# A change to a kernel

A Trainium2 kernel in raw Bass. Each change is traced through the code before it is run; then its result is given, and at the end why.

## The inputs

From the reference program:

~~~python
kernel_name = 'mk_seq_preln_d4_jaxref_r8_9cc96e'
~~~

The reference program's inputs, by name, type and shape:

~~~text
L0_attn_x: float32 [1, 1024, 256]
L0_attn_qn_g: float32 [256]
L0_attn_qn_b: float32 [256]
L0_attn_kvn_g: float32 [256]
L0_attn_kvn_b: float32 [256]
L0_attn_Wq: float32 [256, 256]
L0_attn_bq: float32 [256]
L0_attn_Wkv: float32 [256, 512]
L0_attn_bkv: float32 [512]
L0_attn_Wo: float32 [256, 256]
L0_attn_bo: float32 [256]
L0_attn_ln_g: float32 [16]
L0_attn_ln_b: float32 [16]
L0_ffn_W1: float32 [1024, 256]
L0_ffn_W2: float32 [256, 1024]
L0_ffn_W3: float32 [1024, 256]
L1_attn_WQ_w: float32 [256, 256]
L1_attn_WQ_b: float32 [256]
L1_attn_WK_w: float32 [256, 256]
L1_attn_WK_b: float32 [256]
L1_attn_WV_w: float32 [256, 256]
L1_attn_WV_b: float32 [256]
L1_attn_WO_w: float32 [256, 256]
L1_attn_WO_b: float32 [256]
L1_ffn_w_gate: float32 [256, 1024]
L1_ffn_w_up: float32 [256, 1024]
L1_ffn_w_down: float32 [1024, 256]
L2_attn_W: float32 [512, 256]
L2_attn_b: float32 [512]
L2_ffn_gate_w: float32 [256, 8]
L2_ffn_w_gate_up: float32 [8, 256, 1024]
L2_ffn_w_down: float32 [8, 512, 256]
L2_ffn_shared_gate_up: float32 [256, 1024]
L2_ffn_shared_down: float32 [512, 256]
L3_attn_wq: float32 [256, 256]
L3_attn_wk: float32 [256, 256]
L3_attn_wv: float32 [256, 256]
L3_attn_wo: float32 [256, 256]
L3_ffn_w_gate_up: float32 [2048, 256]
L3_ffn_w_proj: float32 [256, 1024]
~~~

## The kernel

This version passes the check below. Parts that the changes do not touch are left out, as marked.

~~~python
from contextlib import ExitStack
import numpy as np
import concourse.bass as bass
from concourse import mybir
P = 128
N = 1024
D = 256
T = N // P
KD = D // P
H = 1024
HEADS = 16
HD = D // HEADS
# ... lines 13 to 17 left out
CH = 512
NC = N // CH
E = 8
# ... lines 21 to 26 left out
AX = mybir.AxisListType
class Chain:
    def __init__(self, eng, sem):
        self.eng, self.sem, self.n, self.base = eng, sem, 0, 0
    def step(self, ins):
        self.n += 1
        ins.then_inc(self.sem, 1)
        self.eng.wait_ge(self.sem, self.base + self.n)
# ... lines 35 to 39 left out
    steps = [(k, b, a) for k in range(KD) for b, a in (SPLIT if n == 2 else ((0, 0),))]
    return [step + (i == 0, i == len(steps) - 1) for i, step in enumerate(steps)]
def weight_parts(pool, raw, parts, ready, chain_sem):
    pool.wait_ge(*ready)
    pool.tensor_copy(parts[0][:], raw).then_inc(chain_sem, 1)
    pool.wait_ge(chain_sem, 1)
    pool.tensor_tensor(parts[1][:], raw, parts[0][:].bitcast(F32), ALU.subtract)
def sem(nc, own, name):
    own.append(nc.alloc_semaphore(name=name))
    return own[-1]
# ... lines 50 to 52 left out
        own = []
# ... lines 54 to 61 left out
def norm_stage(nc, ctx, m, tag, rotary_norm=None, parts=False, side_work=None, loads=(), ident_ready=None,
               scales_ready=None, second_half=None, keep=None):
# ... lines 64 to 70 left out
        def sb(name, shape, dt=F32):
            return tmp.enter_context(nc.sbuf_tensor(tag + name, shape, dt))
        xn = sb("xn", [P, T, D]) if keep is None else keep
# ... lines 74 to 80 left out
        ps = tmp.enter_context(nc.psum_tensor(tag + "ps", [P, 8, CH], F32))
        block = tmp.enter_context(nc.Block())
        PAIRS = T // 2
# ... lines 84 to 179 left out
        def _(sp):
            for dst, src, s in loads:
                sp.dma_start(dst, src, allow_slow_non_contiguous=True).then_inc(s, 16)
        if side_work is not None:
            @block.gpsimd
            def _(pool):
                side_work(pool)
# ... lines 187 to 204 left out
    mm, z_s, table, turned, centred, squared, var_s, std_s, norm_s, vec, first = (sem(nc, own, "rot" + x) for x in names)
# ... lines 206 to 209 left out
        def sb(name, shape, dt=F32):
            return tmp.enter_context(nc.sbuf_tensor("rot" + name, shape, dt))
        raw = sb("raw", [P, T, NH2, HD])
# ... lines 213 to 217 left out
        ps = tmp.enter_context(nc.psum_tensor("rotps", [P, T, CH], F32))
        block = tmp.enter_context(nc.Block())
# ... lines 220 to 225 left out
        def wide(a, c):
            return stat(a, c).unsqueeze(2).to_broadcast([P, CT * NH2, HD])
# ... lines 228 to 233 left out
        def _(pe):
            pe.wait_ge(*w_ready)
            for t in range(T):
                for part, x in enumerate((xq, xk)):
                    for k in range(KD):
                        ins = pe.matmul(ps[:, t, part * D:part * D + D], x[:, k, t * P:t * P + P],
                                        w[:, k, part * D:part * D + D], start=(k == 0), stop=(k == KD - 1))
                ins.then_inc(mm, 1)
# ... lines 242 to 293 left out
        def _(pool):
            pool.wait_ge(table, 4)
            for c in range(1, CHUNKS):
                pool.wait_ge(z_s, c + 1)
                pool.tensor_tensor(pairs(cross, c, 0), pairs(raw, c, 1), table_of(sn, c, 0), ALU.mult).then_inc(turned, 1)
                pool.tensor_tensor(pairs(cross, c, 1), pairs(raw, c, 0), table_of(sn, c, 1), ALU.mult).then_inc(turned, 1)
                pool.tensor_tensor(chunk(z, c), chunk(raw, c), table_of(cc, c), ALU.mult).then_inc(turned, 1)
        @block.scalar
        def _(act):
            for i in range(CHUNKS + 1):
                if i < CHUNKS:
                    act.wait_ge(centred, i + 1)
                    act.activation(heads(cross, i), heads(z, i), ACT.Square).then_inc(squared, 1)
                if i > 0:
                    act.wait_ge(var_s, i)
                    act.activation(stat(sd, i - 1), stat(var, i - 1), ACT.Sqrt, bias=m.eps5[:], scale=1.0 / HD)\
                       .then_inc(std_s, 1)
# ... lines 311 to 313 left out
        src = m.scratch[w, part, g * GH * HD:(g + 1) * GH * HD, :].rearrange("(h d) n -> d h n", d=HD)
# ... lines 315 to 317 left out
def split_stage(nc, own, m, tag, v_all, xs, ws, v_bias, w_ready, bias, scale=None, z=None):
    names = ("_full", "_whole", "_high", "_rest", "_mid", "_low", "_v_full")
    full, whole_s, high, rest_s, mid, low, v_full = (sem(nc, own, tag + x) for x in names)
    UNITS = [(f, w, c) for f in range(KD) for w in range(2) for c in range(NC)]
    with ExitStack() as tmp:
        parts = m.parts.rearrange("p (w f i n) -> p w f i n", w=2, f=KD, i=3)
        whole, rest = (tmp.enter_context(nc.sbuf_tensor(tag + n, [P, 2, CH], F32)) for n in ("whole", "rest"))
        ps = tmp.enter_context(nc.psum_tensor(tag + "ps", [P, len(UNITS), CH], F32))
        block = tmp.enter_context(nc.Block())
# ... lines 327 to 376 left out
        def _(pool):
            for u in range(len(UNITS)):
                pool.wait_ge(mid, u + 1)
                pool.tensor_tensor(part(u, 2), rest[:, u % 2, :], part(u, 1), ALU.subtract).then_inc(low, 1)
        @block.sync
        def _(sp):
            def write(n):
                f, w = n // 2, n % 2
                sp.wait_ge(low, (n + 1) * NC)
                dst = m.scratch[w, :, f * P:f * P + P, :].rearrange("i p n -> p i n")
# ... lines 387 to 402 left out
def interleave(lead=1.05):
# ... lines 404 to 411 left out
        last = max(u for u in range(NEXP) if PER_HEAD * (j + 1) - 1 in chunks[u])
# ... lines 413 to 416 left out
def attention_stage(nc, ctx, m, tag, v_all, oT):
# ... lines 418 to 426 left out
    with ExitStack() as tmp:
        def sb(name, shape, dt=F32):
            return tmp.enter_context(nc.sbuf_tensor(tag + name, shape, dt))
        def pb(name, shape, dt=F32):
            return tmp.enter_context(nc.psum_tensor(tag + name, shape, dt))
        probs = sb("probs", [P, NP, CH])
        vg = sb("vg", [P, T, GH, 32])
        mx = sb("mx", [P, T, 2])
# ... lines 435 to 441 left out
        block = tmp.enter_context(nc.Block())
# ... lines 443 to 446 left out
        def _(pe):
# ... lines 448 to 466 left out
            def scores(g, u, first, last):
# ... lines 468 to 473 left out
                elif not (first and u < TB):
                    behind = TB if u < TB else banks
# ... lines 476 to 557 left out
        def _(pool):
            for g in range(GROUPS):
                for kt in range(T):
                    if g > 0:
                        pool.wait_ge(pv_done, (g - 1) * NST + STEPS.index((NC - 1, kt)) + 1)
                    pool.tensor_copy(vg[:, kt, :, :], v_all[:, g, kt, :, :]).then_inc(v_ready, 1)
# ... lines 564 to 589 left out
        def _(sp):
            for n in range(2, 4):
                sp.wait_ge(m.written[n], 16)
            for g in range(1, GROUPS):
                sp.wait_ge(m.stacked, g * STACK_SIGNALS)
                for w in range(2):
                    read_stack(sp, m, g, w)
@stage
def out_stage(nc, ctx, m, tag, w, w_ready, bias, oT=None, att=None, turned=None):
    names = ("_tr1", "_norm", "_tr2", "_aT", "_mm", "_res", "_rz", "_had_mm", "_had_b", "_had_v", "_biased")
    tr1, norm, tr2, aT_s, mm, res, rzs, had_mm, had_b, had_v, biased = (sem(nc, ctx, tag + x) for x in names)
    with ExitStack() as tmp:
        def sb(name, shape, dt=F32):
            return tmp.enter_context(nc.sbuf_tensor(tag + name, shape, dt))
# ... lines 604 to 612 left out
        block = tmp.enter_context(nc.Block())
        @block.tensor
        def _(pe):
            def first(t):
# ... lines 617 to 654 left out
        def _(act):
            if turned is not None:
                for i in range(4):
                    act.wait_ge(had_mm, i + 1)
                    act.activation(b1[:, 2 * i:2 * i + 2, :], ps_h[:, i % 2], ACT.Copy, scale=1.0 / 32).then_inc(had_b, 1)
            for t in range(T):
                act.wait_ge(tr2, t + 1)
                if t >= 2:
                    act.wait_ge(mm, t - 1)
                act.activation(aT[:, t % 2, :], ps2[:, t % 2, 0:D], ACT.Copy).then_inc(aT_s, 1)
        @block.vector
        def _(dve):
            def normalise(t):
# ... lines 668 to 671 left out
                dve.reciprocal(rz[:, t % 2, :, :], heads[:, :, HD:HD + 1]).then_inc(rzs, 1)
                dve.wait_ge(rzs, t + 1)
                dve.tensor_tensor(a_tm[:, t % 2, :].rearrange("p (h d) -> p h d", d=HD), heads[:, :, 0:HD],
                                  rz[:, t % 2, :, :].to_broadcast([P, HEADS, HD]), ALU.mult).then_inc(norm, 1)
# ... lines 676 to 682 left out
            def butterflies(level):
# ... lines 684 to 691 left out
                dve.tensor_tensor(bv[:, :, 1, :], av[:, :, 0, :], av[:, :, 1, :], ALU.subtract).then_inc(had_v, 1)
            for i in range(T + 2):
                if i < T and att is None:
                    normalise(i)
                if turned is not None and i in (2, 4, 6):
                    butterflies(i // 2 - 1)
                if i >= 2:
# ... lines 699 to 740 stand in the diff
        ids_f = sb("ids_f", [P, NB])
        ids_i = sb("ids_i", [P, NB], mybir.dt.int32)
        slot_f = sb("slot_f", [P, 2, T])
# ... lines 744 to 751 stand in the diff
        index = m.index.unsqueeze(1).to_broadcast([P, T, E])
        @block.tensor
# ... lines 754 to 769 stand in the diff
                    ins = pe.matmul(ps_count, m.all_ones[:], sel[:, t, :], start=(t == 0), stop=(t == T - 1))
                pe.matmul(ps_rank, m.before[:], sel[:], start=True, stop=False, skip_group_check=True)
                for t in range(T - 1):
# ... lines 773 to 775 left out
                ins.then_inc(ranks, 1)
            def gate_up(u):
                kind, a, f = UNITS[u]
                if kind == "block":
                    pe.wait_ge(xe, a + 1)
                    if a == 0:
                        pe.wait_ge(*raws_ready)
# ... lines 783 to 794 left out
            def turn_x(b):
                pe.wait_ge(got[b % XS], 16 * (b // XS + 1))
                if b >= 1:
                    pe.wait_ge(xe, b)
                for k in range(KD):
                    ins = pe.transpose(ps[:, 7, k * BS:k * BS + BS], x_in[:, b % XS, k * P:k * P + P], m.ident[:])
                ins.then_inc(xt, 1)
            def turn_h(u):
# ... lines 803 to 815 stand in the diff
                    pe.wait_ge(ye, b)
                for f in range(FT):
                    w = dn_raw[:, bass.ds(expert[b], 1), f, :].rearrange("p a n -> p (a n)")
                    ins = pe.matmul(ps[:, 6, 0:D], hT[:, b % 2, f, :], w, start=(f == 0), stop=(f == FT - 1))
                ins.then_inc(yd, 1)
# ... lines 821 to 834 stand in the diff
            for u, (kind, a, f) in enumerate(UNITS):
                if u == B0:
                    pe.wait_ge(ids, 1)
                    for b in range(NB):
                        expert[b] = pe.value_load(ids_i[0:1, b:b + 1], min_val=0, max_val=E - 1)
# ... lines 840 to 915 stand in the diff
                                         m.steps[:, 0:T].unsqueeze(1).to_broadcast([P, E, T]), ALU.is_gt))
# ... lines 917 to 925 stand in the diff
                                         ends[:].unsqueeze(1).to_broadcast([P, NB, E]), ALU.is_ge))
# ... lines 927 to 933 stand in the diff
                ins.then_inc(added, 1)
# ... lines 935 to 1001 stand in the diff
    names = ("_gu", "_sg", "_h", "_hp", "_down", "_added", "_sq", "_acc", "_sum", "_rms", "_inv", "_hi", "_whi", "_wlo")
    gu, sgs, hs, hp, down, added, sqs, acc_s, sum_s, rms, inv, hi, whi, wlo = (sem(nc, ctx, tag + x) for x in names)
    U = NC * ft
    W = ft * P
    TC = CH // P
# ... lines 1007 to 1010 left out
    with ExitStack() as tmp:
        def sb(name, shape, dt=F32):
            return tmp.enter_context(nc.sbuf_tensor(tag + name, shape, dt))
# ... lines 1014 to 1024 left out
        block = tmp.enter_context(nc.Block())
# ... lines 1026 to 1136 left out
        def _(dve):
# ... lines 1138 to 1145 left out
            def add(base, p, c):
# ... lines 1147 to 1151 left out
                for t in range(TC):
                    xt = m.x[:, c * TC + t, :]
# ... lines 1154 to 1201 left out
            def _(pool):
                for n in range(U):
                    pool.wait_ge(sqs, n + 1)
                    to = acc[:, n // ft, :]
                    if n % ft == 0:
                        ins = pool.tensor_copy(to, sq[:, n % 2, :])
                    else:
                        pool.wait_ge(acc_s, n)
                        ins = pool.tensor_tensor(to, to, sq[:, n % 2, :], ALU.add)
                    ins.then_inc(acc_s, 1)
        if loads is not None:
            @block.sync
            def _(sp):
                loads(sp, wlo)
        if out is not None:
            @block.sync
            def _(sp):
                for c in range(NC):
                    sp.wait_ge(added, c + 1)
                    dst = out[0][c * CH:c * CH + CH, :].rearrange("(t p) d -> p t d", p=P)
                    sp.dma_start(dst, m.x[:, c * TC:(c + 1) * TC, :]).then_inc(out[1], 16)
                sp.wait_ge(out[1], 16 * NC)
        if side_work is not None:
            @block.gpsimd
            def _(pool):
                side_work(pool)
@stage
def sparse_ffn_stage(nc, ctx, m, tag, raw, parts, ready):
    names = ("_gu", "_sg", "_h", "_cast", "_keep", "_down", "_added", "_abs", "_cmp", "_cnt", "_whi", "_wlo", "_sel")
    gu, sgs, hs, cast, keep, down, added, abss, cmps, cnt_s, whi, wlo, sel = (sem(nc, ctx, tag + x) for x in names)
    TC = CH // P
    NB = H // P // 4
    NU = NC * NB
    with ExitStack() as tmp:
        def sb(name, shape, dt=F32):
            return tmp.enter_context(nc.sbuf_tensor(tag + name, shape, dt))
# ... lines 1238 to 1246 left out
        block = tmp.enter_context(nc.Block())
        PAIRS = {(0, 1): 0, (0, 2): 1, (1, 2): 3, (0, 3): 2, (1, 3): 4, (2, 3): 5}
# ... lines 1249 to 1319 left out
        def _(dve):
# ... lines 1321 to 1327 left out
            def add(c):
                dve.wait_ge(down, (c + 1) * NB)
                for t in range(TC):
                    xt = m.x[:, c * TC + t, :]
# ... lines 1332 to 1339 left out
            def count(b):
                dve.wait_ge(cmps, b + 1)
                steps = (((0, x(0, 1), x(0, 2), ALU.add), (1, x(1, 2), x(1, 3), ALU.add),
# ... lines 1343 to 1350 left out
            def select_one(b, j):
                op, v = ((ALU.is_ge, 2.0), (ALU.is_gt, 0.0), (ALU.is_gt, -1.0), (ALU.is_lt, 2.0))[j]
                dve.wait_ge(cnt_s, 8 * b + 4 + j + 1)
                dve.scalar_tensor_tensor(out=h[:, b % 2, j, :], in0=cnt[:, j, :], scalar=v,
                                         in1=h[:, b % 2, j, :], op0=op, op1=ALU.mult).then_inc(sel, 1)
            def low_one(b, j):
                dve.wait_ge(cast, 4 * b + j + 1)
                dve.tensor_tensor(hpart[:, 1, j, :], h[:, b % 2, j, :], hpart[:, 0, j, :].bitcast(F32),
                                  ALU.subtract).then_inc(keep, 1)
# ... lines 1360 to 1367 left out
            for b in range(NU):
                for j, work in enumerate((compare, count, select, low_part)):
                    n = b * 4 + j
                    dve.wait_ge(sgs, n + 1)
                    if j == 0 and b >= 2:
                        dve.wait_ge(keep, 4 * b - 4)
                    dve.tensor_tensor(h[:, b % 2, j, :], sg[:, n % 2, :], ps_u[:, n % 2, :], ALU.mult).then_inc(hs, 1)
# ... lines 1375 to 1382 left out
            for j in range(5):
                if j < 4:
                    select_one(NU - 1, j)
                if j > 0:
# ... lines 1387 to 1393 stand in the diff
        hid = tmp.enter_context(nc.sbuf_tensor("rec_hid", [P, KD, N], F32))
        ps = tmp.enter_context(nc.psum_tensor("rec_ps", [P, 8, CH], F32))
        block = tmp.enter_context(nc.Block())
        ORDER = [(f, c) for f in (0, 2, 1, 3) for c in range(NC)]
# ... lines 1398 to 1412 left out
                        ins.then_inc(tr, 1)
        @block.scalar
        def _(act):
            for n, (f, c) in enumerate(ORDER):
# ... lines 1417 to 1422 stand in the diff
                dve.wait_ge(ga, 4 * k + 4)
                dve.tensor_tensor_scan(hid[:, k, :], gv[:, k, :], gv[:, 2 + k, :], 0.0, ALU.mult, ALU.add)\
                   .then_inc(sc, 1)
            for k in range(KD):
                for half in range(2):
                    dve.wait_ge(tr, 2 * k + half + 1)
                    xt = m.x[:, 4 * half:4 * half + 4, k * P:k * P + P]
                    dve.tensor_tensor(xt, ps[:, 2 * k + half, :].rearrange("p (t d) -> p t d", t=4), xt, ALU.add)
@stage
def single_key_stage(nc, own, m, w, w_ready, att, blocks):
    names = ("mm", "ready", "chain", "ex", "used", "turned", "copied", "k_copied")
    mm, ready, chain, ex, used, turned, copied, k_copied = (sem(nc, own, "one_" + x) for x in names)
    RING = 3
    with ExitStack() as tmp:
        def sb(name, shape):
            return tmp.enter_context(nc.sbuf_tensor("one_" + name, shape, F32))
        s, mx, pr = (sb(n, [P, T, HEADS]) for n in ("s", "mx", "pr"))
        ps = tmp.enter_context(nc.psum_tensor("one_qkv", [P, RING, 2, CH], F32))
        ps_b = tmp.enter_context(nc.psum_tensor("one_blocks", [P, 2, N], BF16))
        block = tmp.enter_context(nc.Block())
        def bank(n):
            dst = blocks[n][1]
# ... lines 1445 to 1451 left out
        def _(pe):
            pe.wait_ge(*w_ready)
            for t in range(T):
                if t >= RING:
                    pe.wait_ge(used, t - RING + 1)
# ... lines 1457 to 1505 left out
class Ternary:
    G = 64
    def __init__(self, nc, stack, ctx, raw, w, ready):
        self.raw, self.w, self.ready = raw, w, ready
        self.size = TERN // PIECES
        self.done = ctx.enter_context(nc.semaphore("tern_done"))
        NG = self.size // self.G
        def sb(name, shape, dt):
            return stack.enter_context(nc.sbuf_tensor(name, shape, dt))
        self.a, self.b = (sb(n, [P, NG, self.G], BF16) for n in ("tern_a", "tern_b"))
        self.total, self.limit = (sb(n, [P, NG, 1], F32) for n in ("tern_total", "tern_limit"))
        self.scale = sb("tern_scale", [P, NG, 1], BF16)
    def step(self, dve, piece, n):
        NG, G = self.size // self.G, self.G
        groups = lambda t: t[:, piece * self.size:(piece + 1) * self.size].rearrange("p (g e) -> p g e", e=G)
        wide = lambda v: v[:].to_broadcast([P, NG, G])
        bits = lambda t: t.bitcast(mybir.dt.uint16)
        w = groups(self.w)
        before = piece * (TERN_STEPS + 1) + n
# ... lines 1525 to 1532 left out
        elif n == 2:
            after(0)
            dve.tensor_scalar(self.scale[:], self.total[:], 1.0 / G, 1e-8, ALU.mult, ALU.max).then_inc(self.done, 1)
            dve.scalar_tensor_tensor(out=self.a[:], in0=w, scalar=-1.0, in1=w, op0=ALU.mult, op1=ALU.max)
            after(1)
            dve.tensor_scalar(self.limit[:], self.scale[:], 257.0 / 512.0, None, ALU.mult).then_inc(self.done, 1)
        elif n == 3:
            after(1)
            dve.tensor_tensor(self.b[:], self.a[:], wide(self.limit), ALU.is_gt).then_inc(self.done, 1)
        elif n == 4:
            after(1)
            dve.tensor_tensor(self.a[:], self.b[:], wide(self.scale), ALU.mult).then_inc(self.done, 1)
# ... lines 1545 to 1548 left out
        elif n == 6:
            after(1)
            dve.tensor_tensor(self.a[:], self.b[:], w, ALU.subtract).then_inc(self.done, 1)
# ... lines 1552 to 1554 left out
def build(nc, ap, out):
    with ExitStack() as ctx:
        m = Mem()
        def sb(name, shape, dt=F32, stack=ctx):
            return stack.enter_context(nc.sbuf_tensor(name, shape, dt))
        m.x = sb("x", [P, T, D])
        m.ident = sb("ident", [P, P])
        m.identb = sb("identb", [P, P], BF16)
        m.above = sb("above", [P, P], BF16)
        m.had = sb("had", [P, P])
        m.ones = sb("ones", [P, 1])
        m.eps5 = sb("eps5", [P, 1])
# ... lines 1567 to 1572 stand in the diff
        s = {n: ctx.enter_context(nc.semaphore("load_" + n)) for n in
             ("x", "x_rest", "consts", "l0", "wa0", "a", "l1", "wa1", "a1", "wa2", "b", "zeroed", "experts", "wa3", "raw", "out")}
        made = {n: ctx.enter_context(nc.semaphore("made_" + n)) for n in ("wp1", "wp2")}
        m.consts_ready = (s["consts"], 16 * 5)
        rows = lambda a: a.rearrange("(k p) n -> p k n", p=P)
        wide = lambda a: a.partition_broadcast(P)
        column = lambda a: a.rearrange("(k p) -> p k", p=P)
        I = H // 2
        def on(name, loads):
            return [(dst, src, s[name]) for dst, src in loads]
        def attn_weights(dst, ws):
            return [(dst[:, :, i * D:i * D + D], rows(ap[w])) for i, w in enumerate(ws)]
        def ffn_buffers(stack, tag, width, raw=True, parts=2):
# ... lines 1586 to 1599 left out
        def stack_buffers(stack, layer):
            m.stacks = [sb(n + layer, [P, GROUPS, GH, N], BF16, stack=stack) for n in ("qs", "ks")]
            m.parts = sb("parts" + layer, [P, 2 * KD * 3 * N], BF16, stack=stack)[:]
            m.scratch = nc.dram_tensor("scratch" + layer, [2, 3, D, N], BF16, kind="Internal").ap()
# ... lines 1604 to 1606 left out
        def attention(stack, layer, v_all, wa, ready, bias, turned=None):
# ... lines 1608 to 1610 left out
        with ExitStack() as ffn0:
            raw0 = tuple(sb(n, sh, stack=ffn0) for n, sh in (("raw0_gu", [P, KD, 2 * H]), ("raw0_dn", [P, H // P, D])))
            with ExitStack() as l1w:
                wa1 = sb("wa1", [P, KD, 4 * D], stack=l1w)
                with ExitStack() as l0:
# ... lines 1616 to 1623 left out
                    first = on("consts", [(m.ident[:], ap["c_ident"]), (above32[:], ap["c_above"])])
# ... lines 1625 to 1638 left out
                    with nc.Block() as block:
                        @block.sync
                        def _(sp):
                            for half, n in enumerate(("x", "x_rest")):
                                tiles = slice(half * T // 2, (half + 1) * T // 2)
                                sp.dma_start(m.x[:, tiles, :], ap["x"].rearrange("(t p) d -> p t d", p=P)[:, tiles, :])\
                                  .then_inc(s[n], 16)
                        @block.vector
                        def _(dve):
                            dve.memset(m.ones[:], 1.0)
                            dve.memset(m.ones_row[:], 1.0)
                            dve.memset(m.eps5[:], 1e-5)
                            dve.memset(m.epsf[:], float(np.finfo(np.float32).eps))
                            dve.wait_ge(s["x"], 16)
# ... lines 1653 to 1670 left out
                with ExitStack() as tmp:
                    _, parts = ffn_buffers(tmp, "f0", H, raw=False)
# ... lines 1673 to 1681 left out
                loads = on("l1", [(l1b[:, i * D:i * D + D], wide(ap["L1_attn_W%s_b" % n])) for i, n in ((2, "V"), (3, "O"))]
# ... lines 1683 to 1687 left out
                               side_work=lambda pool: pad_values(pool, v_all))
                    split_stage(nc, ctx, m, "s1", v_all, m.xp, wp1, l1b[:, 2 * D:3 * D], (s["l1"], 64), qk_bias)
                attention(l1, "1", v_all, wa1, (s["wa1"], 64), l1b[:, 3 * D:4 * D])
# ... lines 1691 to 1744 stand in the diff
            for k in range(KD):
                for r in range(0, 2 * H // P, 8):
                    blocks.append(([tern[0][:, r + i, k * P:k * P + P] for i in range(8)],
# ... lines 1748 to 1761 left out
def host_arrays(inputs):
# ... lines 1763 to 1770 left out
    for to, of in (("W1T", "L0_ffn_W1"), ("W3T", "L0_ffn_W3"), ("W2T", "L0_ffn_W2"), ("WQT", "L1_attn_WQ_w"),
                   ("WKT", "L1_attn_WK_w"), ("WVT", "L1_attn_WV_w"), ("WOT", "L1_attn_WO_w"), ("L2WT", "L2_attn_W"),
                   ("L3QT", "L3_attn_wq"), ("L3KT", "L3_attn_wk"), ("L3VT", "L3_attn_wv"), ("L3OT", "L3_attn_wo")):
# ... lines 1774 to 1778 left out
    for n in ("ln_g", "ln_b"):
        a[n + "_rows"] = np.repeat(np.tile(i["L0_attn_" + n], P // HD)[:, None], 2 * KD, axis=1)
# ... lines 1781 to 1785 left out
    freqs = np.arange(0, HD, 2, dtype=np.float32) / np.float32(HD) * np.log(np.float32(30000.0))
    ang = (np.arange(N, dtype=np.float32)[:, None] * freqs[None, :].astype(np.float32)).astype(np.float64)
    co, si = np.cos(ang), np.sin(ang)
# ... lines 1789 to 1794 stand in the diff
    import concourse.bacc as bacc
    from concourse.bass_utils import run_bass_kernel_spmd
    arrays = host_arrays(inputs)
# ... lines 1798 to 1805 left out
~~~

## The check

Each version is built for the chip and then run in the instruction-level simulator with its race detector on. The run must end, and the outputs must be finite and agree with the reference within bounds. A version can fail by a data race, a semaphore race, a deadlock, NaN or inf, wrong values, a read of memory that it has not written, or a refusal by the build. The simulator fills memory that was never written with NaN and refuses most reads of bytes that still belong to an earlier tile. The race detector takes semaphore waits and drains, with what follows from them, as order. Queue order serves between TensorE's matmuls and transposes, except in the row-tile case below; on another engine it does not order a compute instruction's write after an earlier compute instruction's read, whatever the distance. It also counts as data races, when nothing orders them, two engines on one PSUM bank and 32-partition quadrant, reads included; two matmuls from different row tiles of one tiling mode into one bank and quadrant; and two Pool instructions in which different Q7 cores both read or both write the same 16 partitions, the cores being counted from each operand's start partition. A wait on an engine's compute instruction covers its earlier compute instructions. Most reads of SBUF or PSUM bytes last written under another tensor's name are refused, padding included.

## Change 1, to the kernel above

~~~diff
--- before.py
+++ after.py
@@ -699,42 +699,43 @@
                     add(i - 2)
 BS = 128
 NB = 23
+ROW = D + 2
+DEST, WEIGHT = D, D + 1
 @stage
-def moe_stage(nc, own, m, tag, sh, raws, tern, sh_ready, raws_ready, xs, ys, zeroed):
-    names = ("_logits", "_rows", "_turned", "_ex", "_route", "_picked", "_ranks", "_slots", "_placed", "_ids",
+def moe_stage(nc, own, m, tag, sh, raws, tern, sh_ready, raws_ready, xs, ys, zeroed, tern_loads):
+    names = ("_logits", "_ex", "_route", "_picked", "_ranks", "_slots", "_copied", "_placed", "_ids",
              "_gu", "_sg", "_h", "_used", "_added", "_xt", "_xe", "_ht", "_he", "_y", "_ye", "_sums")
-    (logits, rows_s, turned, ex, route, picked, ranks, slots, placed, ids,
+    (logits, ex, route, picked, ranks, slots, copied, placed, ids,
      gu, sgs, hs, used, added, xt, xe, ht, he, yd, ye, sums) = (sem(nc, own, tag + x) for x in names)
     I = H // 2
     FT = I // P
     TC = CH // P
-    UNITS = [("shared", 0, f) for f in range(FT)] + [("block", b, 0) for b in range(NB)] + \
-            [("shared", 1, f) for f in range(FT)]
-    B0 = FT
-    B1 = FT + NB
-    XS, YS = 4, 3
+    UNITS = [("shared", c, f) for c in range(NC) for f in range(FT)] + [("block", b, 0) for b in range(NB)]
+    B0 = NC * FT
+    LAST = len(UNITS)
+    XS, YS = 8, 4
     PAIRS = T // 2
     got = [sem(nc, own, tag + "_got%d" % i) for i in range(XS)]
-    outs = [sem(nc, own, tag + "_out%d" % i) for i in range(YS)]
+    sent = [sem(nc, own, tag + "_sent%d" % i) for i in range(YS)]
     back = [sem(nc, own, tag + "_back%d" % i) for i in range(PAIRS)]
     gu_raw, dn_raw = raws
+    xn = m.xn
     with ExitStack() as tmp:
         def sb(name, shape, dt=F32):
             return tmp.enter_context(nc.sbuf_tensor(tag + name, shape, dt))
         sg = sb("sg", [P, 2, CH])
         h = sb("h", [P, 2, CH])
-        hT = sb("hT", [P, 2, FT, BS])
-        x_in = sb("x_in", [P, XS, D])
+        hT = m.xT[:, 0, :].rearrange("p (i f n) -> p i f n", i=2, f=FT)
+        x_in = sb("x_in", [P, XS, ROW])
         xT_b = sb("xT_b", [P, 2, KD, BS])
-        y = sb("y", [P, YS, D])
+        y = m.xT[:, 1, :].rearrange("p (i d) -> p i d", i=YS)
         y_back = gu_raw[:, 0:2].rearrange("p e k n -> p (e k n)").rearrange("p (i t d) -> p i t d", i=2, t=T)
-        rows = sb("rows", [E, N])
-        lg, eq, sel32 = (sb(n, [P, T, E]) for n in ("lg", "eq", "sel32"))
+        lg, eq, at = (sb(n, [P, T, E]) for n in ("lg", "eq", "at"))
         one = sb("one", [P, 2, T, E])
         where = sb("where", [P, 2, T, E])
         sel = sb("sel", [P, T, E], BF16)
         top = sb("top", [P, 2, T, 1])
-        mx, sm, ix = (sb(n, [P, T, 1]) for n in ("mx", "sm", "ix"))
+        ix, lead, odds, total = (sb(n, [P, T, 1]) for n in ("ix", "lead", "odds", "total"))
         over = sb("over", [P, E, T])
         blocks_of, ends, starts = (sb(n, [P, E]) for n in ("blocks_of", "ends", "starts"))
         past = sb("past", [P, NB, E])
@@ -744,8 +745,7 @@
         slot_i = sb("slot_i", [P, 2, T], mybir.dt.int32)
         ps = tmp.enter_context(nc.psum_tensor(tag + "ps", [P, 8, CH], F32))
         ps_o = ps[:, 4:6, :].rearrange("p b (t d) -> p (b t) d", d=D)
-        ps_rows = ps[:, 6:8, :].rearrange("p b n -> p (b n)")
-        ps_turned = ps[:, 6, 0:T * E].rearrange("p (t e) -> p t e", e=E)
+        ps_lg = ps[:, 6, 0:T * E].rearrange("p (t e) -> p t e", e=E)
         ps_rank = ps[:, 7, 0:T * E].rearrange("p (t e) -> p t e", e=E)
         ps_count = ps[:, 6, T * E:T * E + E]
         block = tmp.enter_context(nc.Block())
@@ -754,16 +754,11 @@
         def _(pe):
             def router_products():
                 pe.wait_ge(*m.gate_ready)
-                for c in range(NC):
+                for t in range(T):
                     for k in range(KD):
-                        ins = pe.matmul(ps_rows[0:E, c * CH:c * CH + CH], m.gate_w[:, k, :],
-                                        m.xT[:, k, c * CH:c * CH + CH], start=(k == 0), stop=(k == KD - 1))
+                        ins = pe.matmul(ps_lg[:, t, :], m.xT[:, k, t * P:t * P + P], m.gate_w[:, k, :],
+                                        start=(k == 0), stop=(k == KD - 1))
                 ins.then_inc(logits, 1)
-            def router_turn():
-                pe.wait_ge(rows_s, 1)
-                for t in range(T):
-                    ins = pe.transpose(ps_turned[:, t, :], rows[:, t * P:t * P + P], m.ident[0:E, 0:E])
-                ins.then_inc(turned, 1)
             def count():
                 pe.wait_ge(picked, 1)
                 for t in range(T):
@@ -803,13 +798,12 @@
                 b = UNITS[u][1]
                 pe.wait_ge(hs, u + 1)
                 if b < 2:
-                    pe.wait_ge(added, 1)
+                    pe.wait_ge(added, NC)
                 else:
                     pe.wait_ge(he, b - 1)
                 for f in range(FT):
                     ins = pe.transpose(ps[:, 4 + b % 2, f * BS:f * BS + BS], h[:, u % 2, f * P:f * P + P], m.ident[:])
                 ins.then_inc(used, 1)
-                ht_of[b] = u + 1
             def down(b):
                 pe.wait_ge(he, b + 1)
                 if b >= 1:
@@ -821,14 +815,13 @@
             def shared_down(u):
                 _, c, f = UNITS[u]
                 pe.wait_ge(hs, u + 1)
-                if c == 1 and f == 0:
-                    pe.wait_ge(he, NB)
+                if c > 0 and f == 0:
+                    pe.wait_ge(added, c)
                 for t in range(TC):
                     ins = pe.matmul(ps_o[:, t, :], h[:, u % 2, t * P:t * P + P], sh[1][:, f, :],
                                     start=(f == 0 and t % 2 == 0), stop=(f == FT - 1 and t % 2 == 1),
                                     skip_group_check=True)
                 ins.then_inc(used, 1)
-            ht_of = {}
             expert = {}
             router_products()
             pe.wait_ge(*sh_ready)
@@ -840,76 +833,70 @@
                     turn_x(0)
                 gate_up(u)
                 if u == 0:
-                    router_turn()
-                if u == 2:
                     count()
-                if B0 <= u < B1 - 1:
+                if B0 <= u < LAST - 1:
                     turn_x(a + 1)
                 if u > 0:
                     if UNITS[u - 1][0] == "shared":
                         shared_down(u - 1)
                     else:
                         turn_h(u - 1)
-                if B0 + 2 <= u < B1 + 2:
+                if u >= B0 + 2:
                     down(u - 2 - B0)
-            shared_down(len(UNITS) - 1)
+            turn_h(LAST - 1)
+            down(NB - 2)
+            down(NB - 1)
         @block.scalar
         def _(act):
-            act.wait_ge(logits, 1)
-            act.activation(rows[:], ps_rows[0:E, :], ACT.Copy).then_inc(rows_s, 1)
+            def x_part(b):
+                act.wait_ge(xt, b + 1)
+                act.activation(xT_b[:, b % 2], ps[:, 7, 0:KD * BS].rearrange("p (k n) -> p k n", k=KD), ACT.Copy)\
+                   .then_inc(xe, 1)
+            def h_part(b):
+                act.wait_ge(used, B0 + b + 1)
+                if b >= 2:
+                    act.wait_ge(yd, b - 1)
+                act.activation(hT[:, b % 2].rearrange("p f n -> p (f n)"), ps[:, 4 + b % 2, :], ACT.Copy).then_inc(he, 1)
+            act.activation(xn[:, 1, :, 0:D], xn[:, 0, :, 0:D], ACT.Copy).then_inc(copied, 1)
+            act.wait_ge(ex, 1)
+            act.activation(odds[:], lead[:], ACT.Exp).then_inc(ex, 1)
             for u, (kind, a, f) in enumerate(UNITS):
                 if u == B0:
-                    act.wait_ge(xt, 1)
-                    act.activation(xT_b[:, 0], ps[:, 7, 0:KD * BS].rearrange("p (k n) -> p k n", k=KD), ACT.Copy)\
-                       .then_inc(xe, 1)
+                    x_part(0)
                 act.wait_ge(gu, u + 1)
                 if u >= 2:
                     act.wait_ge(hs, u - 1)
                 act.activation(sg[:, u % 2, :], ps[:, u % 2, :], ACT.Silu).then_inc(sgs, 1)
-                if u == 0:
-                    act.wait_ge(ex, 1)
-                    act.activation(lg[:], lg[:], ACT.Exp).then_inc(ex, 1)
-                if B0 <= u < B1 - 1:
-                    b = a + 1
-                    act.wait_ge(xt, b + 1)
-                    act.activation(xT_b[:, b % 2], ps[:, 7, 0:KD * BS].rearrange("p (k n) -> p k n", k=KD), ACT.Copy)\
-                       .then_inc(xe, 1)
-                if B0 + 1 <= u < B1 + 1:
-                    b = u - 1 - B0
-                    act.wait_ge(used, u)
-                    if b >= 2:
-                        act.wait_ge(yd, b - 1)
-                    act.activation(hT[:, b % 2].rearrange("p f n -> p (f n)"), ps[:, 4 + b % 2, :], ACT.Copy).then_inc(he, 1)
+                if B0 <= u < LAST - 1:
+                    x_part(a + 1)
+                if u > B0:
+                    h_part(a - 1)
+            h_part(NB - 1)
         @block.vector
         def _(dve):
             c = Chain(dve, route)
             def wide(a):
                 return a[:].to_broadcast([P, T, E])
-            def probabilities():
-                dve.wait_ge(turned, 1)
-                c.step(dve.tensor_reduce(mx[:, :, 0], ps_turned, AX.X, ALU.max))
-                dve.tensor_tensor(lg[:], ps_turned, wide(mx), ALU.subtract).then_inc(ex, 1)
-            def choose(i):
+            def choose(i, rows):
                 peak, mask = top[:, i], one[:, i]
-                c.step(dve.tensor_reduce(peak[:, :, 0], lg[:], AX.X, ALU.max))
-                c.step(dve.tensor_tensor(eq[:], lg[:], peak.to_broadcast([P, T, E]), ALU.is_ge))
+                c.step(dve.tensor_reduce(peak[:, :, 0], rows, AX.X, ALU.max))
+                if i == 1:
+                    dve.tensor_tensor(lead[:], top[:, 1], top[:, 0], ALU.subtract).then_inc(ex, 1)
+                c.step(dve.tensor_tensor(eq[:], rows, peak.to_broadcast([P, T, E]), ALU.is_ge))
                 c.step(dve.tensor_tensor(eq[:], eq[:], index, ALU.mult))
                 c.step(dve.tensor_reduce(ix[:, :, 0], eq[:], AX.X, ALU.min))
                 c.step(dve.tensor_tensor(mask, index, wide(ix), ALU.is_equal))
-                if i == 0:
-                    c.step(dve.scalar_tensor_tensor(out=lg[:], in0=mask, scalar=-2.0, in1=lg[:], op0=ALU.mult, op1=ALU.add))
             def choices():
+                dve.wait_ge(logits, 1)
+                choose(0, ps_lg)
+                c.step(dve.scalar_tensor_tensor(out=lg[:], in0=one[:, 0], scalar=-3.0e38, in1=ps_lg, op0=ALU.mult, op1=ALU.add))
+                choose(1, lg[:])
+                dve.tensor_tensor(sel[:], one[:, 0], one[:, 1], ALU.add).then_inc(picked, 1)
                 dve.wait_ge(ex, 2)
-                c.step(dve.tensor_reduce(sm[:, :, 0], lg[:], AX.X, ALU.add))
-                c.step(dve.reciprocal(sm[:], sm[:]))
-                c.step(dve.tensor_tensor(lg[:], lg[:], wide(sm), ALU.mult))
-                choose(0)
-                choose(1)
-                dve.tensor_tensor(sel[:], one[:, 0], one[:, 1], ALU.add).then_inc(picked, 1)
-            def weights():
-                c.step(dve.tensor_tensor(sm[:], top[:, 0], top[:, 1], ALU.add))
-                c.step(dve.reciprocal(sm[:], sm[:]))
-                c.step(dve.tensor_tensor(top[:], top[:], sm[:].unsqueeze(1).to_broadcast([P, 2, T, 1]), ALU.mult))
+                c.step(dve.tensor_scalar(total[:], odds[:], 1.0, None, ALU.add))
+                c.step(dve.reciprocal(top[:, 0], total[:]))
+                dve.tensor_copy(xn[:, 0, :, WEIGHT:WEIGHT + 1], top[:, 0]).then_inc(slots, 1)
+                dve.tensor_tensor(xn[:, 1, :, WEIGHT:WEIGHT + 1], odds[:], top[:, 0], ALU.mult).then_inc(slots, 1)
             def places():
                 dve.wait_ge(ranks, 1)
                 c.step(dve.tensor_tensor(over[:], ps_count.unsqueeze(2).to_broadcast([P, E, T]),
@@ -917,9 +904,9 @@
                 c.step(dve.tensor_reduce(blocks_of[:], over[:], AX.X, ALU.add))
                 c.step(dve.tensor_tensor_scan(ends[:], m.steps[:, T:T + E], blocks_of[:], 0.0, ALU.mult, ALU.add))
                 c.step(dve.tensor_tensor(starts[:], ends[:], blocks_of[:], ALU.subtract))
-                c.step(dve.scalar_tensor_tensor(out=sel32[:], in0=starts[:].unsqueeze(1).to_broadcast([P, T, E]),
+                c.step(dve.scalar_tensor_tensor(out=at[:], in0=starts[:].unsqueeze(1).to_broadcast([P, T, E]),
                                                 scalar=float(BS), in1=ps_rank, op0=ALU.mult, op1=ALU.add))
-                c.step(dve.tensor_tensor(where[:], one[:], sel32[:].unsqueeze(1).to_broadcast([P, 2, T, E]), ALU.mult))
+                c.step(dve.tensor_tensor(where[:], one[:], at[:].unsqueeze(1).to_broadcast([P, 2, T, E]), ALU.mult))
                 c.step(dve.tensor_reduce(slot_f[:], where[:], AX.X, ALU.add))
                 dve.tensor_copy(slot_i[:], slot_f[:]).then_inc(slots, 1)
                 c.step(dve.tensor_tensor(past[:], m.steps[:, T + E:T + E + NB].unsqueeze(2).to_broadcast([P, NB, E]),
@@ -927,7 +914,7 @@
                 c.step(dve.tensor_reduce(ids_f[:], past[:], AX.X, ALU.add))
                 dve.tensor_scalar(ids_i[:], ids_f[:], float(E - 1), None, ALU.min).then_inc(ids, 1)
             def add_shared(half):
-                dve.wait_ge(used, FT if half == 0 else len(UNITS))
+                dve.wait_ge(used, FT * (half + 1))
                 for t in range(TC):
                     i = half * TC + t
                     ins = dve.tensor_tensor(m.x[:, i, :], ps_o[:, t, :], m.x[:, i, :], ALU.add)
@@ -935,67 +922,69 @@
             def y_out(b):
                 dve.wait_ge(yd, b + 1)
                 if b >= YS:
-                    dve.wait_ge(outs[b % YS], 16 * (b // YS))
-                dve.tensor_copy(y[:, b % YS, :], ps[:, 6, 0:D]).then_inc(ye, 1)
+                    dve.wait_ge(sent[b % YS], 16 * (b // YS))
+                dve.tensor_scalar(y[:, b % YS, :], ps[:, 6, 0:D], x_in[:, b % XS, WEIGHT:WEIGHT + 1], None, ALU.mult)\
+                   .then_inc(ye, 1)
             steps = 0
-            probabilities()
+            dve.wait_ge(*m.gate_ready)
+            dve.tensor_copy(xn[:, :, :, DEST].bitcast(mybir.dt.int32), m.dest[:]).then_inc(slots, 1)
+            choices()
+            places()
             for u, (kind, a, f) in enumerate(UNITS):
                 dve.wait_ge(sgs, u + 1)
                 if u >= 2:
                     dve.wait_ge(used, u - 1)
                 dve.tensor_tensor(h[:, u % 2, :], sg[:, u % 2, :], ps[:, 2 + u % 2, :], ALU.mult).then_inc(hs, 1)
-                if u == 0:
-                    choices()
-                if u == 2:
-                    places()
-                    weights()
-                if u == B0:
-                    add_shared(0)
-                if B0 + 2 <= u < B1 + 2:
+                if u in (FT, 2 * FT):
+                    add_shared(u // FT - 1)
+                if u >= B0 + 2:
                     y_out(u - 2 - B0)
                 for _ in range(3 if B0 < u else 0):
                     if steps < PIECES * TERN_STEPS:
                         tern.step(dve, steps // TERN_STEPS, steps % TERN_STEPS)
                         steps += 1
-            add_shared(1)
-            dve.wait_ge(added, 2)
+            y_out(NB - 2)
+            y_out(NB - 1)
+            dve.wait_ge(added, NC)
             for q in range(PAIRS):
-                dve.wait_ge(back[q], 16 * 4)
+                dve.wait_ge(back[q], 32)
                 for i in range(2):
-                    for t in (2 * q, 2 * q + 1):
-                        if i == 1:
-                            dve.wait_ge(sums, t + 1)
-                        ins = dve.scalar_tensor_tensor(out=m.x[:, t, :], in0=y_back[:, i, t, :], scalar=top[:, i, t, :],
-                                                       in1=m.x[:, t, :], op0=ALU.mult, op1=ALU.add)
-                        if i == 0:
-                            ins.then_inc(sums, 1)
+                    if i == 1:
+                        dve.wait_ge(sums, q + 1)
+                    tiles = slice(2 * q, 2 * q + 2)
+                    ins = dve.tensor_tensor(m.x[:, tiles, :], y_back[:, i, tiles, :], m.x[:, tiles, :], ALU.add)
+                    if i == 0:
+                        ins.then_inc(sums, 1)
         @block.sync
         def _(sp):
-            for b in range(NB + 3):
-                if b == 0:
-                    sp.wait_ge(placed, 16 * 2 * T)
-                if b < NB:
-                    if b >= XS:
-                        sp.wait_ge(xt, b - XS + 1)
-                    sp.dma_start(x_in[:, b % XS, :], xs[b * BS:b * BS + BS, :]).then_inc(got[b % XS], 16)
-                if b >= 3:
-                    sp.wait_ge(ye, b - 2)
-                    sp.dma_start(ys[(b - 3) * BS:(b - 2) * BS, :], y[:, (b - 3) % YS, :]).then_inc(outs[(b - 3) % YS], 16)
+            for dst, src, s in tern_loads:
+                sp.dma_start(dst, src).then_inc(s, 16)
+            sp.wait_ge(placed, 16 * 2 * T)
+            for b in range(NB):
+                if b >= XS:
+                    sp.wait_ge(sent[b % YS], 16 * ((b - XS) // YS + 1))
+                sp.dma_start(x_in[:, b % XS, :], xs[b * BS:b * BS + BS, :]).then_inc(got[b % XS], 16)
+            for i in range(YS):
+                sp.wait_ge(sent[i], 16 * ((NB - i + YS - 1) // YS))
+            by_tile = ys[1:1 + 2 * N, :].rearrange("(i t p) d -> p i t d", i=2, p=P)
+            for q in range(PAIRS):
+                tiles = slice(2 * q, 2 * q + 2)
+                for i in range(2):
+                    sp.dma_start(y_back[:, i, tiles, :], by_tile[:, i, tiles, :]).then_inc(back[q], 16)
         @block.gpsimd
         def _(pool):
             pool.wait_ge(*zeroed)
-            pool.wait_ge(slots, 1)
+            pool.wait_ge(copied, 1)
+            pool.wait_ge(slots, 4)
             for t in range(T):
                 for i in range(2):
                     pool.indirect_dma_start(xs[:, :], bass.IndirectOffsetOnAxis(ap=slot_i[:, i, t:t + 1], axis=0),
-                                            m.xn[:, t, :], None).then_inc(placed, 16)
-            for i in range(YS):
-                pool.wait_ge(outs[i], 16 * ((NB - i + YS - 1) // YS))
-            for t in range(T):
-                for i in range(2):
-                    pool.indirect_dma_start(y_back[:, i, t, :], None, ys[:, :],
-                                            bass.IndirectOffsetOnAxis(ap=slot_i[:, i, t:t + 1], axis=0))\
-                        .then_inc(back[t // 2], 16)
+                                            xn[:, i, t, :], None).then_inc(placed, 16)
+            for b in range(NB):
+                pool.wait_ge(ye, b + 1)
+                dest = x_in[:, b % XS, DEST:DEST + 1].bitcast(mybir.dt.int32)
+                pool.indirect_dma_start(ys[:, :], bass.IndirectOffsetOnAxis(ap=dest, axis=0), y[:, b % YS, :], None)\
+                    .then_inc(sent[b % YS], 16)
 @stage
 def ffn_stage(nc, ctx, m, tag, ft, raw, parts, ready, sets=1, scale=None, sums=False, loads=None, side_work=None, routed=False,
               out=None, ternary=None):
@@ -1387,7 +1376,7 @@
                     low_one(NU - 1, j - 1)
             add(NC - 1)
 @stage
-def recurrence_stage(nc, ctx, m, w):
+def recurrence_stage(nc, ctx, m, w, loads):
     mm, ga, sc, tr = (sem(nc, ctx, "rec_" + n) for n in ("mm", "ga", "sc", "tr"))
     with ExitStack() as tmp:
         gv = tmp.enter_context(nc.sbuf_tensor("rec_gv", [P, 4, N], F32))
@@ -1417,6 +1406,10 @@
                 act.wait_ge(mm, n + 1)
                 act.activation(gv[:, f, c * CH:c * CH + CH], ps[:, n, :], ACT.Sigmoid if f < 2 else ACT.Tanh,
                                bias=m.l2b[:, f:f + 1]).then_inc(ga, 1)
+        @block.sync
+        def _(sp):
+            for dst, src, s in loads:
+                sp.dma_start(dst, src).then_inc(s, 16)
         @block.vector
         def _(dve):
             for k in range(KD):
@@ -1567,6 +1560,8 @@
         m.ones_row = sb("ones_row", [MP, P], BF16)
         m.epsf = sb("epsf", [P, 1])
         index = sb("index", [P, E])
+        xs = nc.dram_tensor("slots_in", [NB * BS, ROW], F32, kind="Internal").ap()
+        ys = nc.dram_tensor("rows_out", [1 + 2 * N, D], F32, kind="Internal").ap()
         m.index = index[:]
         m.gate_w = sb("gate_w", [P, KD, E])
         m.l2b = sb("l2b", [P, 4])
@@ -1691,54 +1686,52 @@
             with ExitStack() as tmp:
                 _, parts = ffn_buffers(tmp, "f1", H, raw=False)
                 m.xp = x_parts(tmp, "x3")
-                norm_stage(nc, ctx, m, "n3", parts=True)
+                norm_stage(nc, ctx, m, "n3", parts=True, loads=on("zeroed", [
+                    (xs.rearrange("(b p) d -> p b d", p=P), ap["c_empty"].unsqueeze(1).to_broadcast([P, NB, ROW]))]))
                 sparse_ffn_stage(nc, ctx, m, "f1", raw0, parts, (s["a1"], 48))
         tern_all = sb("tern", [P, TERN], BF16)
         tern = [tern_all[:, 0:2 * H * KD].rearrange("p (r d) -> p r d", d=D),
                 tern_all[:, 2 * H * KD:].rearrange("p (k h) -> p k h", h=H)]
-        xs, ys = (nc.dram_tensor(n, [NB * BS, D], F32, kind="Internal").ap() for n in ("slots_in", "slots_out"))
         with ExitStack() as moe:
             gu_raw = sb("gu_raw", [P, E, KD, 2 * I], stack=moe)
             dn_raw = sb("dn_raw", [P, E, I // P, D], stack=moe)
             shared = (sb("shared_gu", [P, KD, 2 * I], stack=moe), sb("shared_dn", [P, I // P, D], stack=moe))
-            zero = sb("zero", [P, D], stack=moe)
             m.steps = sb("steps", [P, T + E + NB], stack=moe)
+            m.dest = sb("dest", [P, 2, T], mybir.dt.int32, stack=moe)
             before32 = sb("before32", [P, P], stack=moe)
             m.before, m.all_ones = (sb(n, [P, P], BF16, moe) for n in ("before", "all_ones"))
             gue = ap["L2_ffn_w_gate_up"].rearrange("e (k p) n -> p e k n", p=P)
             dne = ap["L2_ffn_w_down"].rearrange("e (k p) n -> p e k n", p=P)
-            m.gate_ready = (s["wa2"], 16 * 5)
+            m.gate_ready = (s["wa2"], 16 * 6)
+            def expert_loads(first, behind):
+                return sum((on("experts", [(gu_raw[:, e], gue[:, e]), (dn_raw[:, e], dne[:, e])])
+                            for e in range(first, behind)), [])
             with ExitStack() as rec:
                 wa2 = sb("wa2", [P, KD, 2 * D], stack=rec)
                 loads = on("wa2", [(wa2[:], rows(ap["L2WT"])), (m.l2b[:], column(ap["L2_attn_b"])),
                                    (m.gate_w[:], rows(ap["L2_ffn_gate_w"])), (before32[:], ap["c_before"]),
-                                   (m.steps[:], wide(ap["c_steps"]))])
+                                   (m.steps[:], wide(ap["c_steps"])), (m.dest[:], ap["c_dest"])])
                 loads += on("b", [(shared[0][:], rows(ap["L2_ffn_shared_gate_up"])),
                                   (shared[1][:], rows(ap["L2_ffn_shared_down"]))])
-                loads += on("zeroed", [(xs.rearrange("(b p) d -> p b d", p=P), zero[:].unsqueeze(1).to_broadcast([P, NB, D]))])
-                for e in range(E):
-                    loads += on("experts", [(gu_raw[:, e], gue[:, e]), (dn_raw[:, e], dne[:, e])])
+                loads += expert_loads(0, 3)
                 m.xp = x_parts(rec, "x4")
                 wp2 = weight_buffers(rec, "wp2", 2 * D)
                 def prepare(pool):
-                    weight_parts(pool, wa2[:], wp2, (s["wa2"], 16 * 5), made["wp2"])
+                    weight_parts(pool, wa2[:], wp2, (s["wa2"], 16 * 6), made["wp2"])
                     pool.tensor_copy(m.before[:], before32[:])
                     pool.memset(m.all_ones[:], 1.0)
-                with nc.Block() as block:
-                    @block.vector
-                    def _(dve):
-                        dve.memset(zero[:], 0.0)
                 norm_stage(nc, ctx, m, "n4", parts=True, loads=loads, side_work=prepare)
-                recurrence_stage(nc, ctx, m, wp2)
+                recurrence_stage(nc, ctx, m, wp2, loads=expert_loads(3, 6))
             m.xT = sb("xT5", [P, KD, N], stack=moe)
-            m.xn = sb("xn5", [P, T, D], stack=moe)
+            m.xn = sb("xn5", [P, 2, T, ROW], stack=moe)
             t_raw = sb("traw", [P, TERN], stack=moe)
-            norm_stage(nc, ctx, m, "n5", keep=m.xn, loads=on("raw", [
+            norm_stage(nc, ctx, m, "n5", keep=m.xn[:, 0, :, 0:D], loads=expert_loads(6, 8))
+            ternary = Ternary(nc, moe, ctx, t_raw, tern_all, (s["raw"], 32))
+            tern_loads = on("raw", [
                 (t_raw[:, 0:2 * H * KD].rearrange("p (r d) -> p r d", d=D), rows(ap["L3_ffn_w_gate_up"])),
-                (t_raw[:, 2 * H * KD:].rearrange("p (k h) -> p k h", h=H), rows(ap["L3_ffn_w_proj"]))]))
-            ternary = Ternary(nc, moe, ctx, t_raw, tern_all, (s["raw"], 32))
+                (t_raw[:, 2 * H * KD:].rearrange("p (k h) -> p k h", h=H), rows(ap["L3_ffn_w_proj"]))])
             moe_stage(nc, ctx, m, "f2", shared, (gu_raw, dn_raw), ternary, (s["b"], 32), (s["experts"], 16 * 2 * E),
-                      xs, ys, (s["zeroed"], 16))
+                      xs, ys, (s["zeroed"], 16), tern_loads)
         with ExitStack() as last:
             _, parts = ffn_buffers(last, "f3", H, raw=False, parts=1)
             blocks = []
@@ -1789,6 +1782,8 @@
     a["c_cossin"] = np.concatenate([co, co, -si, si], axis=1).astype(np.float32)
     a["c_index"] = np.arange(-E, 0).astype(np.float32)
     a["c_before"] = (r[:, None] < r[None, :]).astype(np.float32)
+    a["c_empty"] = np.zeros((P, ROW), dtype=np.float32)
+    a["c_dest"] = (1 + r[:, None, None] + N * np.arange(2)[None, :, None] + P * np.arange(T)[None, None, :]).astype(np.int32)
     a["c_steps"] = np.concatenate([np.arange(0, N, BS), np.ones(E), np.arange(NB)]).astype(np.float32)
     return {k: np.ascontiguousarray(v) for k, v in a.items()}
 def kernel(**inputs):
~~~

### Trace

1. Hunks in order.
- `ROW = 258`, `DEST = 256`, `WEIGHT = 257`. `UNITS` is now 8 shared units, then 23 blocks, so `B0 = 8`, `LAST = 31`. `XS, YS = 8, 4`. `outs` becomes `sent`, `copied` is new. `hT` and `y` alias `m.xT[:, 0]` and `m.xT[:, 1]`.
- PSUM: `ps_lg` sits in bank 6; `ps_rows` and `ps_turned` are gone.
- PE: the router writes logits token-major; `turn_h` waits `added >= NC`; `shared_down` waits `added >= c`; `count()` moves to u = 0; new tail.
- ACT: `x_part`, `h_part`, a copy into `xn[:, 1]`, Exp of `lead`.
- DVE: top-2 on logits, writes of DEST and WEIGHT, `y_out` scales by the weight, final adds wait on `back[q] >= 32`.
- SP loads `x_in` and reads `ys` back. Pool scatters `xn` into `xs`, then `y` into `ys` by `dest`.
- `recurrence_stage` gains loads. `xs` and `ys` are reshaped, and `xs` is filled from `c_empty`. `wa2` count is 6. Expert loads are split 0-3, 3-6, 6-8. `c_dest` is new.

2. Load counts. `wa2` has six loads, 96, which matches both waits. `experts`: 2 × (3 + 3 + 2) = 16 loads, 256, which matches `16 * 2 * E`. `raw`: two loads on SP, 32. `zeroed`: one load, 16. All agree.

3. `slots`, `ex`, `copied`. `slots` is raised by the DEST copy, two WEIGHT writes and the `slot_i` copy, all on DVE: 4, and Pool waits for 4. `ex`: DVE's `lead` gives 1, ACT waits 1, Exp gives 2, DVE waits 2. The ACT copy writes columns 0..255 of `xn[:, 1]` and DVE writes 256 and 257, so the bytes are disjoint. `xn[:, 0, :, 0:D]` comes from n5 through `keep`. All 258 columns of both halves have a writer before Pool's three waits pass.

4. Does the early DVE work deadlock? `choices()` needs `logits`, which PE raises first. At u = 0 PE issues `gate_up(0)` and then `count()`, which waits on `picked`; that comes before `dve.wait_ge(ex, 2)`. ACT reaches Exp before its unit loop. `places()` gets `ranks` from `count()`. No cycle forms.

5. Bank 6. DVE reads `ps_lg`, each read under `c.step`, before `picked`; PE writes `ps_count` after `picked`. `down(0)` at u = 10 overwrites columns 0..255. It follows `pe.wait_ge(ids, 1)` at u = 8, and `ids` ends `places()`, covering the reads of `ps_count` and `ps_rank`. `turn_x(0)` into bank 7 is behind that wait too. In the router each tile's group of two matmuls closes before the next `start`, which clears bits but leaves data, as the Trainium skill, "PSUM — Partial Sum Buffer", states.

6. Banks 4 and 5. `add_shared(0)` at u = 4 waits `used >= 4` (units 0..3). `shared_down(4)` is issued at u = 5 and waits `added >= 1`. `add_shared(1)` at u = 8 waits `used >= 8`, raised by `shared_down(7)` at PE's u = 8. `turn_h(8)` at u = 9 waits `added >= 2`. `h_part(0)` waits `used >= 9`, which is `turn_h(8)`; `h_part(22)` waits 31, which is `turn_h(30)`. The counts line up to the tail.

7. Does `hT` overwrite `m.xT[:, 0]` under a shared read? The last shared `gate_up` is u = 7. `h_part(0)` waits on `turn_h(8)`, a later PE instruction, which covers it. `y_out(0)` waits `yd >= 1`, later again. Both are views of `xT5`, so the name is unchanged. Block units take their input after `xe`; the operand lines 783 to 794 are left out.

8. `x_in` ring. Load b ≥ 8 waits `sent[b % 4] >= 16 * ((b - 8) // 4 + 1)`. For b = 8 this is `sent[0] >= 16` (scatter 0), for b = 12 it is `sent[0] >= 32` (scatter 4), for b = 22 it is `sent[2] >= 64` (scatter 14, slot 6). That scatter follows `ye`, then `yd`, then `turn_x`, so all three readers of the slot are done. `y_out(4)` waits `sent[0] >= 16` before scatter 4 can issue, so one DMA is in flight per `sent` semaphore. The final waits are 96, 96, 96, 80, for 6, 6, 6 and 5 blocks. DVE's read of WEIGHT is ordered through `got`, `xt`, `xe`, `gu` and `yd`.

9. `y_back` aliases `gu_raw[:, 0:2]`. SP writes it after all `sent`, hence after `down(22)` and every `gate_up`. Each `back[q]` gets two DMAs and is waited at the full 32. Rows 1..2048 of `ys` are `1 + p + 1024 i + 128 t`, each named by one token and choice, matching `"(i t p) d"`.

10. What do empty slots do in the second scatter? `xs` holds 23 × 128 = 2944 rows and 2048 are placed, so 896 rows keep `c_empty`. Their DEST word is 0.0, which is 0 as int32, so they all go to row 0 of `ys`. The old SP store wrote `ys[(b - 3) * BS:(b - 2) * BS]`, disjoint per block. Now 896 rows span at least 7 blocks. Used blocks total at most 16 + 7 = 23; any unused trailing blocks are wholly empty, and each expert's last block is partly so.

11. Are these writes ordered? Pool waits only on `pool.wait_ge(ye, b + 1)`. `ye` for b follows `sent[b % 4] >= 16 * (b // 4)`, which orders scatter b after scatter b − 4 and nothing nearer. Chains therefore run only within one residue mod 4, apart from indirect paths through the load waits, which lie 8 blocks back. With about 256 rows per expert, most experts take 2 or 3 blocks, ends land near 19 to 21, and blocks 21 and 22 are likely both empty, or sit beside a partial block. Scatters 21 and 22 both write `ys[0]` on `sent[1]` and `sent[2]` with no wait between them. The Trainium skill, "DMA: Bandwidth & Descriptors", states that a shared queue does not order two DMAs and that only the completion semaphore does. It also says that indices repeated within one scatter leave a single writer's data. Row 0 is never read, so values are unharmed, but two unordered writes hit the same DRAM bytes.

12. Does the first scatter show the same pattern? Its 16 DMAs name `xs[:, :]` without waits, but `slot_i` values are unique, so no byte is written twice. The overlap of step 11 is real and new.

13. Remaining places. Empty rows give 0 × 0, which is finite. DEST words travel only by DMA and an int32 copy; `turn_x` reads columns 0..255. The weights 1/(1 + odds) and odds/(1 + odds) equal the renormalised softmax. Space per partition: `xn5` +8320, `x_in` +4160, `dest` +64; `hT` −4096, `y` −3072, `rows` −4096, `zero` −1024. The net is about +256 bytes.

14. Weighing. Counts, rings, aliases and values close. The open finding is the write-after-write on `ys[0]` from neighbouring block scatters, which holds whenever two blocks within three of each other contain empty slots; 896 empty rows make that close to certain. The forecast is a data race in DRAM. A pass would need the check to overlook overlapping indirect writes.

Verdict before the run: it fails with a data race (chance of passing: 42 in 100).

### Result

The version failed with a data race.

~~~text
RaceCondition: Single-core race (core 0)
WRITE(rows_out) without proper synchronization with prior op WRITE(rows_out) that updates f2_sent3 to 16, but this WRITE only waited on f2_sent3 >= 0 since its last clear or decrement (4 increments before that are not counted). Both are SDMA packets (numbered per (queue, engine) ring, over the whole run, in the order their producers registered them): prior is packets on SWDGE queue 0 (qPoolDynamic) engines 0,1,2,3,4,5,6,7,8,9,10,11,12,13,14,15 (#19 on engine 0); current is packets on SWDGE queue 0 (qPoolDynamic) engines 8,9,10,11,12,13,14,15 (#21 on engine 0): the two DMAs spray these bytes ov [cut]
Prior Instruction I-12406 :  PL DMACopy out=[dt.float32@rows_out_set:[[256, 2049], [1, 256]]] in=[dt.float32@xT5_set+1792:[[2048, 128], [1, 256]], dt.int32@f2x_in_set+1030:[[2064, 128], [1, 1]], R[Pool_last_index_12404]] queue=qPoolDynamic mode=Copy oob_is_err=True cce_op=AluOpType.bypass single_packet=False ant_dge_precooked=False  update:S[f2_sent3]+=16
Current Instruction I-12414 :  PL DMACopy out=[dt.float32@rows_out_set:[[256, 2049], [1, 256]]] in=[dt.float32@xT5_set+1280:[[2048, 128], [1, 256]], dt.int32@f2x_in_set+1546:[[2064, 128], [1, 1]], R[Pool_last_index_12412]] queue=qPoolDynamic mode=Copy oob_is_err=True cce_op=AluOpType.bypass single_packet=False ant_dge_precooked=False  update:S[f2_sent1]+=16
~~~

## Trying a fix

Steps 10 and 11 found it. Offsets 1792 and 1030 name scatter 3 (`f2_sent3`, 16); 1280 and 1546 name scatter 5 (`f2_sent1`). Both write row 0 of `rows_out`. The message is cut after the engines. `c_empty` set it off; each empty slot needs its own row.

~~~diff
--- before.py
+++ after.py
@@ -1562,5 +1562,5 @@
         index = sb("index", [P, E])
         xs = nc.dram_tensor("slots_in", [NB * BS, ROW], F32, kind="Internal").ap()
-        ys = nc.dram_tensor("rows_out", [1 + 2 * N, D], F32, kind="Internal").ap()
+        ys = nc.dram_tensor("rows_out", [1 + 2 * N + NB * BS, D], F32, kind="Internal").ap()
         m.index = index[:]
         m.gate_w = sb("gate_w", [P, KD, E])
@@ -1688,5 +1688,5 @@
                 m.xp = x_parts(tmp, "x3")
                 norm_stage(nc, ctx, m, "n3", parts=True, loads=on("zeroed", [
-                    (xs.rearrange("(b p) d -> p b d", p=P), ap["c_empty"].unsqueeze(1).to_broadcast([P, NB, ROW]))]))
+                    (xs.rearrange("(b p) d -> p b d", p=P), ap["c_empty"].rearrange("(b p) d -> p b d", p=P))]))
                 sparse_ffn_stage(nc, ctx, m, "f1", raw0, parts, (s["a1"], 48))
         tern_all = sb("tern", [P, TERN], BF16)
@@ -1783,5 +1783,6 @@
     a["c_index"] = np.arange(-E, 0).astype(np.float32)
     a["c_before"] = (r[:, None] < r[None, :]).astype(np.float32)
-    a["c_empty"] = np.zeros((P, ROW), dtype=np.float32)
+    a["c_empty"] = np.zeros((NB * BS, ROW), dtype=np.float32)
+    a["c_empty"].view(np.int32)[:, DEST] = 1 + 2 * N + np.arange(NB * BS)
     a["c_dest"] = (1 + r[:, None, None] + N * np.arange(2)[None, :, None] + P * np.arange(T)[None, None, :]).astype(np.int32)
     a["c_steps"] = np.concatenate([np.arange(0, N, BS), np.ones(E), np.arange(NB)]).astype(np.float32)
~~~

Empty slot s now names row 2049 + s, at most 4992 of 4993 rows, so no two slots share a destination, within a scatter or between scatters. The rows read back stay 1 to 2048, and no SBUF, wait or count changes. The risks are the left-out input plumbing, which must take the larger `c_empty` with its small int32 bit patterns, and a second fault the first race hid. The rings recount cleanly, so a pass is likely. Chance of passing: 86 in 100.

The patched version passed the check.

The pass confirms that separate rows for empty slots remove the race; the patched version was not run on a chip. The patch cures the fault for the check: the writes to the same bytes are gone, no wait is added, and the scatters can still overlap. It gives up DRAM space, for 2944 more rows of `ys` and a larger `c_empty`. Row 0 now serves nothing; the `1 +` offsets could go.

## Why change 1 failed

Within one ring, a later packet's write is not ordered after an earlier packet's write, and nothing is ordered across engines. The Trainium skill, "DMA: Bandwidth & Descriptors", leaves only the completion semaphore to order two DMAs. Before the change no such wait was needed here, as each block's store had its own rows of `ys`. By the code row 0 is never read, so a chip's results would be unharmed (not run).

On a chip. Only the checker objects to this; by the code and the pages no harm to the result on a chip follows (not run).

The trace in hindsight. Steps 10 and 11 decided it, by the right cause.

Step 11 is false in "Chains therefore run only within one residue mod 4": `ye` for block b follows the `sent` waits of every earlier `y_out` on DVE, so scatter b follows all scatters up to b − 4; only b − 3 to b − 1 are unordered, as step 14 has it. Its pair, blocks 21 and 22, was a guess about the routing; the message reports another. Step 10 says too much in "each expert's last block is partly so": an expert whose row count is a multiple of 128 fills its last block. Step 7 rested on left-out operand lines of `gate_up`. The failing run settles step 14's doubt: the check does catch overlapping indirect writes of two DMAs. The patched version passed with the load counts, rings and aliases of steps 2 to 9 unchanged.

To carry over. When a contiguous store becomes an index-driven scatter, work out which index the padding rows carry. If they share one dump row, scatters in flight together write the same bytes unordered, so give every slot a destination of its own or, where as here the dump row is never read and the padding rows written to it are all identical, make each scatter wait for the completion semaphore of the earlier ones.
